# A change to a kernel

A Trainium2 kernel in raw Bass. Each change is traced through the code before it is run; then its result is given, and at the end why.

## The inputs

From the reference program:

~~~python
kernel_name = 'mk_decoder_preln_d2_seqx_r4_d5b6ad'
~~~

The reference program's inputs, by name, type and shape:

~~~text
x: float32 [4, 512, 256]
ctx_512: float32 [4, 1024, 128]
L0_attn_Wq: float32 [256, 256]
L0_attn_bq: float32 [256]
L0_attn_Wk: float32 [256, 256]
L0_attn_bk: float32 [256]
L0_attn_Wv: float32 [256, 256]
L0_attn_bv: float32 [256]
L0_xattn_Wk: float32 [256, 256]
L0_xattn_bk: float32 [256]
L0_xattn_Wq: float32 [256, 256]
L0_xattn_bq: float32 [256]
L0_xattn_Wv: float32 [256, 256]
L0_xattn_bv: float32 [256]
L0_xattn_Wck: float32 [128, 256]
L0_xattn_bck: float32 [256]
L0_xattn_Wcq: float32 [256, 256]
L0_xattn_bcq: float32 [256]
L0_xattn_Wcv: float32 [128, 256]
L0_xattn_bcv: float32 [256]
L0_xattn_Wp: float32 [256, 256]
L0_xattn_bp: float32 [256]
L0_ffn_weight: float32 [256, 256]
L0_ffn_bias: float32 [256]
L1_attn_W_qkv: float32 [256, 768]
L1_attn_b_qkv: float32 [768]
L1_attn_W_out: float32 [256, 256]
L1_attn_b_out: float32 [256]
L1_attn_w_sur: float32 [256]
L1_attn_b_sur: float32 []
L1_attn_threshold: float32 []
L1_xattn_ln1_g: float32 [256]
L1_xattn_ln1_b: float32 [256]
L1_xattn_ln2_g: float32 [256]
L1_xattn_ln2_b: float32 [256]
L1_xattn_a1_wq: float32 [16, 256, 32]
L1_xattn_a1_wk: float32 [16, 256, 32]
L1_xattn_a1_wv: float32 [16, 256, 32]
L1_xattn_a1_li1_w: float32 [512, 256]
L1_xattn_a1_li1_b: float32 [256]
L1_xattn_a1_lnx_g: float32 [256]
L1_xattn_a1_lnx_b: float32 [256]
L1_xattn_a1_lny_g: float32 [256]
L1_xattn_a1_lny_b: float32 [256]
L1_xattn_a1_ln3_g: float32 [256]
L1_xattn_a1_ln3_b: float32 [256]
L1_xattn_a1_li2_w: float32 [256, 1024]
L1_xattn_a1_li2_b: float32 [1024]
L1_xattn_a1_li3_w: float32 [1024, 256]
L1_xattn_a1_li3_b: float32 [256]
L1_xattn_a2_wq: float32 [16, 256, 32]
L1_xattn_a2_wk: float32 [16, 128, 32]
L1_xattn_a2_wv: float32 [16, 128, 32]
L1_xattn_a2_li1_w: float32 [512, 256]
L1_xattn_a2_li1_b: float32 [256]
L1_xattn_a2_lnx_g: float32 [256]
L1_xattn_a2_lnx_b: float32 [256]
L1_xattn_a2_lny_g: float32 [128]
L1_xattn_a2_lny_b: float32 [128]
L1_xattn_a2_ln3_g: float32 [256]
L1_xattn_a2_ln3_b: float32 [256]
L1_xattn_a2_li2_w: float32 [256, 1024]
L1_xattn_a2_li2_b: float32 [1024]
L1_xattn_a2_li3_w: float32 [1024, 256]
L1_xattn_a2_li3_b: float32 [256]
L1_ffn_Wg: float32 [256, 8]
L1_ffn_bg: float32 [8]
L1_ffn_W1: float32 [8, 256, 1024]
L1_ffn_b1: float32 [8, 1024]
L1_ffn_W2: float32 [8, 1024, 256]
L1_ffn_b2: float32 [8, 256]
~~~

## The kernel

This version passes the check below. Parts that the changes do not touch are left out, as marked.

~~~python
from contextlib import ExitStack, contextmanager
import concourse.bass as bass
from concourse import mybir
F32 = mybir.dt.float32
BF16 = mybir.dt.bfloat16
U32 = mybir.dt.uint32
ALU = mybir.AluOpType
ACT = mybir.ActivationFunctionType
AX = mybir.AxisListType
P = 128
B, T, C = 4, 512, 256
TC, CC = 1024, 128
QT, KT, CT = T // P, C // P, TC // P
H, J = 16, 4
HG, W = H // J, 32
D16 = C // H
BANK = 512
EPS = 1e-5
# ... lines 19 to 24 left out
def build(nc, dram, out):
    ctx = ExitStack()
    with ctx:
        ctx.enter_context(nc.allow_non_contiguous_dma(reason="bias vectors to columns, once"))
        psum = ctx.enter_context(nc.psum_tensor("psum", [P, 8, BANK], F32))
        x5 = nc.dram_tensor("x_after_layers", [B, P, QT, C], F32, kind="Internal").ap()
        ident = ctx.enter_context(nc.sbuf_tensor("ident", [P, P], F32))
        nhalf = ctx.enter_context(nc.sbuf_tensor("nhalf", [P, QT * QT], F32))
        b1c = ctx.enter_context(nc.sbuf_tensor("b1c", [P, NE, FT], F32))
# ... lines 34 to 40 left out
def stage(nc, tag, *names):
    with ExitStack() as s:
        sems = [s.enter_context(nc.semaphore(f"{tag}_{n}")) for n in names]
        with nc.Block() as block:
            yield (block, *sems)
        nums = sorted(x.num for x in sems)
        while nums:
            n = next((i for i, v in enumerate(nums) if v != nums[0] + i), len(nums))
            nc.all_engine_barrier(sems_to_clear=range(nums[0], nums[0] + n))
            nums = nums[n:]
def chained(eng, sem):
    count = [0]
    def then(ins):
        count[0] += 1
        ins.then_inc(sem, 1)
        eng.wait_ge(sem, count[0])
    return then
def norm_stats(nc, tag, src, stats, mv, rstd, eps_var, nhalf, n, sems):
    chain, var_ready, rstd_ready = sems
    def on_vector(dve, then, i=0, src=src, row=None):
# ... lines 61 to 78 left out
def decoder_layers(nc, es, dram, x5, psum, ident, nhalf, b1c):
    def sb(name, shape, dt=F32):
        return es.enter_context(nc.sbuf_tensor(name, shape, dt))
# ... lines 82 to 89 left out
    wBck = sb("wBck", [P, 1, 2 * C])
    wBv, wBcv = sb("wBv", [P, KT, C]), sb("wBcv", [P, 1, C])
    wBp = sb("wBp", [P, HG, C])
    colB, colQK = sb("colB", [P, 2, HG]), sb("colQK", [P, 4, HG])
# ... lines 94 to 102 left out
    R = {n: rows[:, i, :] for i, n in enumerate(
# ... lines 104 to 107 left out
    Ccol, at, column_of = {}, 0, {}
# ... lines 109 to 124 left out
    xh = x_pair[:, 0:2, :].rearrange("p a (b n) -> p (a b) n", n=C)
    xT = x_pair[:, 2:4, :]
    cT, cnT = c_pair[:, 0:1, :], c_pair[:, 1:2, :]
    yT = sb("yT", [P, HG, T])
    stack = sb("stack", [P, 16384], BF16)
# ... lines 130 to 136 left out
    stats, mv = sb("stats", [P, CT, 6]), sb("mv", [P, CT, 2])
    eps_var, rstd = sb("eps_var", [P, CT]), sb("rstd", [P, CT])
    small, inverse = sb("small", [P, 32]), sb("inverse", [P, QT * J])
    yT2 = yT[:, KT:2 * KT, :]
    work = stack[:, :].bitcast(F32)
    hT = work[:, 0:FT * T].rearrange("p (f n) -> p f n", f=FT)
    V = vbig[:, 0:QT * H * W].rearrange("p (k n) -> p k n", k=QT)
    Vc = vbig[:, :].rearrange("p (k n) -> p k n", k=CT)
# ... lines 145 to 150 stand in the diff
    def load_qkv(eng, i):
        if i == 0:
            for m, n in enumerate("qkv"):
                eng.dma_start(wA[:, :, m * C:(m + 1) * C],
                              dram[f"L0_attn_W{n}"].rearrange("(k p) n -> p k n", p=P)).then_inc(slot_loaded[i], 16)
            return
        for w, n in ((w1q, "wq"), (w1k, "wk"), (w1v, "wv")) if i == 1 else ((w2q, "wq"),):
# ... lines 158 to 164 left out
    context = prob[:, 0, :, :].rearrange("p a (t n) -> p (a t) n", n=CC)
    normed_context = prob[:, 1, :, :].rearrange("p a (t n) -> p (a t) n", n=CC)
    def load_context(eng, which):
        eng.dma_start(context[:, :, :], dram["ctx_512"][which].rearrange("o (t p) c -> p (o t) c", p=P)).then_inc(rows_in, 16)
# ... lines 169 to 180 left out
        then(dve.tensor_reduce(amax, s3, AX.X, ALU.max, apply_absolute_value=True))
# ... lines 182 to 198 left out
    amax, scale, rscale = (ob[:, i * 32:(i + 1) * 32] for i in range(3))
# ... lines 200 to 203 left out
    n_late = [0]
    with stage(nc, "start", "blanked", "cleared", "shaped", "zeroed", "linear_in", "small_in", "small_turned", "columns",
# ... lines 206 to 208 left out
        heads = [(w, dram[f"L0_xattn_{n}"].rearrange("(k p) n -> p k n", p=P), raw)
                 for w, n, raw in zip((wBq, wBk, wBcq, wBck), ("Wq", "Wk", "Wcq", "Wck"), unpadded)]
        n_small = len(column_of) + 7
        early_rows, late_rows = list(R.items())[:4], list(R.items())[4:]
        @block.sync
        def _(sp):
# ... lines 215 to 220 stand in the diff
            for w, source, raw in heads:
                sp.dma_start(raw[:, 0:w.shape[1], :], source).then_inc(raw_in, 16)
            late(wBv[:, :, :], dram["L0_xattn_Wv"].rearrange("(k p) n -> p k n", p=P))
            late(wBcv[:, :, :], dram["L0_xattn_Wcv"].rearrange("(k p) n -> p k n", p=P))
            sp.wait_ge(zeroed, 2)
            for dst, n in ((wBp, "L0_xattn_Wp"), (wDo, "L1_attn_W_out")):
# ... lines 227 to 239 left out
        def _(act):
# ... lines 241 to 243 left out
            for i, n in enumerate(("bv", "bcv", "bq", "bk", "bcq", "bck")):
                at_ = n_cols + i * HG
                places = yT[at_:at_ + HG, 0, 0:P].rearrange("g (j w) -> g j w", w=W)
                act.dma_start(places[:, :, 0:D16] if i < 2 else places[:, :, D16:W],
                              dram[f"L0_xattn_{n}"].rearrange("(g j d) -> g j d", j=J, d=D16)).then_inc(small_in, 16)
# ... lines 249 to 252 left out
            act.wait_ge(raw_in, 16 * len(heads))
# ... lines 254 to 258 left out
            for n, dst in late_rows:
                act.dma_start(dst, spread(dram[n])).then_inc(loads, 16)
# ... lines 261 to 264 left out
            act.copy(colQK[:, :, :].rearrange("p i g -> p (i g)"), psum[:, KT, n_cols + 2 * HG:n_rows]).then_inc(columns, 1)
# ... lines 266 to 324 left out
    def keep_running(pe, times, bank, at=3 * P):
        for _ in range(times):
            pe.matmul(psum[:, bank, at:at + P], ident[:, :], ident[:, :], start=True, stop=True, skip_group_check=True)
    def norm(tag, src, dst=None, turns=(), gain=None, n=QT, width=C, also=None, first=None, more=(), idle=(0, 0),
             beside=None):
        kts = width // P
        passes = [(src, dst, gain)] + list(more)
        jobs, before, loading = first or ((), None, None)
        names = ("dc", "var_ready", "rstd_ready", "normed", "turned", "raw_turned", "summed", "made",
                 "prepared", "pc", "beside_summed")
        with stage(nc, tag, *names) as (block, dc, var_ready, rstd_ready, normed, turned, raw_turned,
# ... lines 336 to 340 left out
                def _(sp):
                    loading(sp)
            @block.gpsimd
            def _(pool):
                if before is not None:
                    before(pool, chained(pool, pc))
                    pool.sem_inc(prepared, 1)
                for i in range(len(passes)):
                    on_pool(pool, i)
            @block.vector
            def _(dve):
# ... lines 352 to 361 left out
                for i, (src_, dst_, gain_) in enumerate(passes):
# ... lines 363 to 367 left out
                    for t in range(n):
                        ins = dve.tensor_scalar(dst_[:, t, :], src_[:, t, :], mv[:, t, 0:1], rstd[:, t:t + 1],
# ... lines 370 to 428 left out
    def products(tag, jobs, before=None, start_wait=None, storing=None):
        on = {"act": [j for j in jobs if j[0] == "act"], "dve": [j for j in jobs if j[0] == "dve"]}
# ... lines 431 to 454 left out
            def _(act):
                evacuate(act, "act")
            @block.vector
            def _(dve):
                if before is not None:
                    dve.wait_ge(prepared, 1)
                evacuate(dve, "dve")
            @block.gpsimd
            def _(pool):
                if before is not None:
                    before(pool, chained(pool, pc))
                    pool.sem_inc(prepared, 1)
            if storing is not None:
                @block.sync
                def _(sp):
                    for t in range(QT):
                        sp.wait_ge(dve_free, t + 1)
                        storing(sp, t).then_inc(stored, 16)
                    sp.wait_ge(stored, 16 * QT)
# ... lines 474 to 507 left out
        kts, halves, scale = n_keys // P, n_keys // BANK, W ** -0.5
# ... lines 509 to 553 left out
        before = list(range(n_before))
# ... lines 555 to 822 left out
    def narrow_heads(tag, q, k, v, V, n_keys, QTg, KTg, MQ, MK, causal=False, add=None, ready=0):
        (wq, bq, srcQ), (wk, bk, srcK), wv = q, k, v
        kts, halves, scale = n_keys // P, n_keys // BANK, D16 ** -0.5
# ... lines 826 to 872 left out
        before = list(range(n_before))
# ... lines 874 to 898 left out
        with stage(nc, tag, "projected", "taken", "split_by_pool", "stored", "placed_a", "placed_b", "measured", "freed",
# ... lines 900 to 1045 left out
            def _(act):
# ... lines 1047 to 1052 left out
                for i, (kind, g, h) in enumerate(jobs):
# ... lines 1054 to 1064 left out
                    bias = (bq if kind == "q" else bk)[:, g:g + 1]
# ... lines 1066 to 1074 left out
                for n, (g, kt) in enumerate(steps):
                    q0 = first_query(kt)
                    for p in range(2):
# ... lines 1078 to 1081 left out
                        act.activation(prob[:, i % 4, :, q0:T], psum[:, 2 * p:2 * p + 2, q0:T], ACT.Exp,
                                       scale=scale).then_inc(exped, 1)
# ... lines 1084 to 1102 left out
            def _(dve):
# ... lines 1104 to 1130 left out
                dve.memset(V[:, :, :].rearrange("p t (h w) -> p (t h) w", w=W)[:, :, D16:W], 1.0).then_inc(pads_one, 1)
# ... lines 1132 to 1152 left out
    def invert(dve, g, gathered, inverted):
        dve.wait_ge(gathered, g + 1)
        dve.reciprocal(inverse[:, :], psum[:, 6 + g % 2, 0:QT * J]).then_inc(inverted, 1)
# ... lines 1156 to 1164 left out
    def divide(dve, then, g, spread_in, divided, g0=0, add=None):
        bank = psum[:, 6 + g % 2, :]
        dve.wait_ge(spread_in, g + 1)
        if add is None:
            dve.tensor_tensor(yT[:, g0 + g, :], ob[:, :], bank, ALU.mult).then_inc(divided, 1)
        else:
            then(dve.tensor_tensor(ob[:, :], ob[:, :], bank, ALU.mult))
            dve.scalar_tensor_tensor(yT[:, g0 + g, :], ob[:, :], add[:, g0 + g:g0 + g + 1],
                                     yT[:, g0 + g, :], ALU.add, ALU.add).then_inc(divided, 1)
        dve.wait_ge(divided, g + 1)
    e = Shared()
    e.Ccol, e.R, e.ROWS, e.V, e.Vc, e.add_rows, e.amax = \
        Ccol, R, ROWS, V, Vc, add_rows, amax
    e.whole_heads, e.stack, e.colQK, e.nhalf, e.minus_one = whole_heads, stack, colQK, nhalf, minus_one
    e.keep_running = keep_running
    e.narrow_heads, e.avg, e.bA, e.bD, e.cT, e.cnT, e.colB = \
        narrow_heads, avg, bA, bD, cT, cnT, colB
    e.dram, e.hT, e.ident, e.into_rows, e.load_qkv = \
        dram, hT, ident, into_rows, load_qkv
# ... lines 1184 to 1189 stand in the diff
        load_kv, kv_loaded, a2_stored, a2_terms, a2_keys, a2_values
    e.parts2, e.prob, e.products, e.psum,  e.quantise, e.stats, e.hide_below = \
        parts2, prob, products, psum, quantise, stats, hide_below
    e.q_stack, e.rs, e.rscale, e.scal, e.scale, e.slot_loaded, e.sm, e.small = \
        q_stack, rs, rscale, scal, scale, slot_loaded, sm, small
    e.vbig, e.w1k, e.w1q, e.w1v, e.w2k = \
        vbig, w1k, w1q, w1v, w2k
    e.w2q, e.w2v, e.wA, e.wBck, e.wBcq, e.wBcv, e.wBk = \
# ... lines 1198 to 1200 left out
    e.w_li2, e.w_li3, e.w_sur, e.work, e.x, e.x5, e.xT = \
        w_li2, w_li3, w_sur, work, x, x5, xT
    e.xa, e.xh, e.xo, e.yT, e.yT2 = \
# ... lines 1204 to 1206 left out
    e.loads, e.n_late = loads, n_late[0]
    e.x_pair, e.c_all, e.vbig_all, e.prob_all, e.parts_all = x_pair, c_all, vbig_all, prob_all, parts_all
    with nc.Fori(0, B, hint_back_edge=True) as b:
        batch(e, b)
    with stage(nc, "after", "unused") as (block, _u):
        @block.sync
# ... lines 1213 to 1226 stand in the diff
                 [(xT, Ccol[a1 + "lnx_g"], Ccol[a1 + "lnx_b"]), (yT2, Ccol[a1 + "lny_g"], Ccol[a1 + "lny_b"])])
    work, stack = e.work, e.stack
    e.whole_heads("e1", (e.w1q, xT), (e.w1k, yT2), e.w1v, e.V, T,
                  work[:, 0:2048].rearrange("p (g n) -> p g n", g=HG), work[:, 2048:4096].rearrange("p (g n) -> p g n", g=HG),
                  stack[:, 8192:12288].rearrange("p (s j n) -> p s j n", s=2, j=J),
                  stack[:, 12288:16384].rearrange("p (s j n) -> p s j n", s=2, j=J),
# ... lines 1233 to 1243 left out
    mlp_unit(e, 2, xa, storing=lambda sp, t: sp.dma_start(x5[:, t, :], xa[:, t, :]), following=following)
# ... lines 1245 to 1249 left out
def twice_normed(e, first, gain, turns):
    nc, psum, ident, x, xh, xa = e.nc, e.psum, e.ident, e.x, e.xh, e.xa
    stats, mv, eps_var, rstd = e.stats, e.mv, e.eps_var, e.rstd
    jobs, row, _none = first
    N = 2 * P
    HALVES = ((0, 1), (2, 3))
    with stage(nc, "Do", "prepared", "joined", "added", "dc", "var_ready", "rstd_ready", "normed", "turned") as (
            block, prepared, joined, added, dc, var_ready, rstd_ready, normed, turned):
        @block.tensor
        def _(pe):
# ... lines 1260 to 1263 left out
            for h in range(2):
                e.keep_running(pe, (24, 14)[h], 3)
                pe.wait_ge(normed, 2 * h + 2)
# ... lines 1267 to 1273 left out
        def _(act):
            for h in range(2):
                act.wait_ge(turned, h + 1)
                for target, g, b_ in turns:
                    for k in range(KT):
                        act.activation(target[:, k, h * N:(h + 1) * N], psum[:, h, k * N:(k + 1) * N], ACT.Identity,
                                       bias=b_[:, k:k + 1], scale=g[:, k:k + 1])
        @block.gpsimd
        def _(pool):
            for t in range(QT):
                pool.tensor_tensor(x[:, t, :], x[:, t, :], row, ALU.add).then_inc(prepared, 1)
            for h in range(2):
                s = slice(2 * h, 2 * h + 2)
                for i in range(2):
                    pool.wait_ge(var_ready, 2 * h + i + 1)
                    pool.tensor_tensor(rstd[:, s], eps_var[:, s], e.nhalf[:, 0:2], ALU.pow).then_inc(rstd_ready, 1)
        @block.vector
        def _(dve):
            then = chained(dve, dc)
            def join(t):
                dve.wait_ge(joined, t + 1)
                dve.wait_ge(prepared, t + 1)
                jobs[t][1](dve, psum[:, 4 + t, 0:C]).then_inc(added, 1)
                dve.wait_ge(added, t + 1)
                return dve.bn_stats(stats[:, t, :], x[:, t, :])
            def variance(h, factor, shift):
                for t in HALVES[h]:
                    last = dve.bn_aggr(mv[:, t, :], stats[:, t, :])
                then(last)
                s = slice(2 * h, 2 * h + 2)
                dve.tensor_scalar(eps_var[:, s], mv[:, s, 1], factor, shift, ALU.mult, ALU.add).then_inc(var_ready, 1)
            def both_norms(h):
# ... lines 1306 to 1309 left out
                dve.wait_ge(rstd_ready, 2 * h + 1)
# ... lines 1311 to 1318 left out
            def normalise(h):
                dve.wait_ge(rstd_ready, 2 * h + 2)
                for t in HALVES[h]:
                    dve.tensor_scalar(xh[:, t, :], xa[:, t, :], mv[:, t, 0:1], rstd[:, t:t + 1],
                                      ALU.subtract, ALU.mult).then_inc(normed, 1)
# ... lines 1324 to 1333 left out
def mlp_unit(e, i, target, storing=None, then_norms=None, following=None):
    nc, psum, ident, R, Ccol = e.nc, e.psum, e.ident, e.R, e.Ccol
    a = f"L1_xattn_a{i}_"
    w_li1, xo, xa, xh, xT, hT, yT = e.w_li1[i - 1], e.xo, e.xa, e.xh, e.xT, e.hT, e.yT
    stats, mv, eps_var, rstd = e.stats, e.mv, e.eps_var, e.rstd
    ln3_g, ln3_b, li2_b = Ccol[a + "ln3_g"], Ccol[a + "ln3_b"], Ccol[a + "li2_b"]
    N = 2 * P
    HALVES = ((0, 1), (2, 3))
# ... lines 1342 to 1344 left out
    FALL = (2, 3, 4, 5)
# ... lines 1346 to 1352 left out
    with stage(nc, f"u{i}", "prepared", "joined", "added", "dc", "var_ready", "rstd_ready", "normed", "turned", "xT_in",
# ... lines 1354 to 1357 left out
        def _(sp):
            if i == 2:
                load_mlp(e, sp, 2)
            else:
                sp.dma_start(e.work[:, 4096:8192], e.a2_keys).then_inc(keys_in, 16)
                sp.dma_start(e.vbig[:, :], e.a2_values).then_inc(stored, 16)
                for g in range(1, HG):
                    sp.wait_ge(split, g)
                    sp.dma_start(e.a2_terms[g - 1].rearrange("i p n -> p i n"), terms[:, g - 1, :, :]).then_inc(stored, 16)
                sp.wait_ge(stored, 16 * HG)
            if storing is not None:
                e.load_context(sp, following)
                sp.wait_ge(spare, 2)
# ... lines 1371 to 1378 stand in the diff
                for k in range(HG):
                    if k == HG - 1:
                        pe.wait_ge(yT_in, t + 1)
                    last = pe.matmul(psum[:, t, 0:C], yT[:, k, t * P:(t + 1) * P], w_li1[:, k, :],
                                     start=(k == 0), stop=(k == HG - 1))
                last.then_inc(joined, 1)
            def turn(h, round_, bank):
                pe.wait_ge(normed, QT * round_ + 2 * h + 2)
# ... lines 1387 to 1391 left out
            def rise(h, f):
                m = h * FT + f
                if m in (2, 3):
                    pe.wait_ge(added, m - 1)
# ... lines 1396 to 1418 left out
            pe.wait_ge(added, QT)
# ... lines 1420 to 1432 left out
        def _(act):
            act.preload_act_table_set("gelu_and_others")
            def take(h, round_, bank):
                act.wait_ge(turned, 2 * round_ + h + 1)
                g, b_ = outs[round_]
                for k in range(KT):
                    act.activation(xT[:, k, queries(h)], psum[:, bank, k * N:(k + 1) * N], ACT.Identity,
                                   bias=b_[:, k:k + 1], scale=g[:, k:k + 1]).then_inc(xT_in, 1)
# ... lines 1441 to 1444 left out
            for m in range(2 * FT):
# ... lines 1446 to 1451 left out
                act.activation(hT[:, f, queries(h)], psum[:, RISE[m % 4], 0:N], ACT.Gelu,
                               bias=li2_b[:, f:f + 1]).then_inc(acted, 1)
# ... lines 1454 to 1457 left out
        def _(pool):
# ... lines 1459 to 1467 left out
            for h in range(2):
                pool.wait_ge(normed, 2 * h + 2)
                for n, part in enumerate(parts):
                    for t in HALVES[h]:
                        p_ = part[:, t, :] if len(part.shape) == 3 else part
                        ins = pool.tensor_tensor(xo[:, t, :], xo[:, t, :], p_, ALU.add)
                    then(ins)
                pool.sem_inc(spare, 1)
            if i == 1:
                for g in range(1, HG):
                    pool.wait_ge(rounded, g)
                    pool.tensor_tensor(terms[:, g - 1, 1, :], keys[:, g, :], terms[:, g - 1, 0, :],
                                       ALU.subtract).then_inc(split, 1)
# ... lines 1481 to 1485 left out
        def _(dve):
            then = chained(dve, dc)
            def join(t):
                dve.wait_ge(joined, t + 1)
                dve.wait_ge(prepared, t + 1)
                dve.tensor_tensor(xo[:, t, :], psum[:, t, 0:C], xo[:, t, :], ALU.add).then_inc(added, 1)
                dve.wait_ge(added, t + 1)
                return dve.bn_stats(stats[:, t, :], xo[:, t, :])
            def variance(h):
                for t in HALVES[h]:
                    last = dve.bn_aggr(mv[:, t, :], stats[:, t, :])
                then(last)
                s = slice(2 * h, 2 * h + 2)
                dve.tensor_scalar(eps_var[:, s], mv[:, s, 1], EPS, None, ALU.add).then_inc(var_ready, 1)
            def normalise(n, h, src):
                dve.wait_ge(rstd_ready, n)
                for t in HALVES[h]:
                    dve.tensor_scalar(xh[:, t, :], src[:, t, :], mv[:, t, 0:1], rstd[:, t:t + 1],
                                      ALU.subtract, ALU.mult).then_inc(normed, 1)
            for t in range(QT):
                part = slice(t * P, (t + 1) * P)
                dve.reciprocal(e.rs[:, part], psum[:, 7, part]).then_inc(inverted, 1)
# ... lines 1508 to 1517 left out
            for h in range(2):
                dve.wait_ge(spare, h + 1)
                for t in HALVES[h]:
                    dve.wait_ge(fallen, t + 1)
                    ins = dve.tensor_tensor(target[:, t, :], psum[:, FALL[t], 0:C], xo[:, t, :], ALU.add)
                    ins.then_inc(done, 1)
# ... lines 1524 to 1530 left out
                dve.wait_ge(rstd_ready, 3 + 2 * h)
# ... lines 1532 to 1534 left out
                for t in HALVES[h]:
                    last = dve.scalar_tensor_tensor(xa[:, t, :], xa[:, t, :], rstd[:, t:t + 1], bias_row, ALU.mult, ALU.add)
                then(last)
                for t in HALVES[h]:
                    last = dve.bn_stats(stats[:, t, :], xa[:, t, :])
                then(last)
# ... lines 1541 to 1550 stand in the diff
    mv = e.scr[:, 32:32 + 2 * QT].rearrange("p (t s) -> p t s", s=2)
# ... lines 1552 to 1560 stand in the diff
            for t in range(CT):
                last = pe.transpose(psum[:, 6 + t // 4, t % 4 * P:(t % 4 + 1) * P], context[:, t, :], ident[:, :])
            last.then_inc(raw_turned, 1)
            e.keep_running(pe, 2, 5)
            for h in range(2):
                pe.wait_ge(normed, 2 * h + 2)
# ... lines 1567 to 1571 left out
            pe.wait_ge(e.slot_loaded[0], 48)
            for i, (t, n0, n) in enumerate(parts):
                if i >= 4:
                    pe.wait_ge(taken, i - 3)
                pe.wait_ge(xT_in, t // 2 + 1)
                for k in range(KT):
# ... lines 1578 to 1598 stand in the diff
                s = slice(2 * h, 2 * h + 2)
                pool.wait_ge(var_ready, h + 1)
                pool.tensor_tensor(rstd[:, s], eps_var[:, s], e.nhalf[:, 0:2], ALU.pow).then_inc(rstd_ready, 1)
            pool.wait_ge(var_ready, 3)
            pool.tensor_tensor(e.rstd[:, 0:CT], e.eps_var[:, 0:CT], e.nhalf[:, 0:CT], ALU.pow).then_inc(rstd_ready, 1)
        @block.vector
        def _(dve):
            then = chained(dve, dc)
            def variance(h):
                for t in HALVES[h]:
                    last = dve.bn_stats(stats[:, t, :], x[:, t, :])
                then(last)
                for t in HALVES[h]:
                    last = dve.bn_aggr(mv[:, t, :], stats[:, t, :])
                then(last)
                s = slice(2 * h, 2 * h + 2)
                dve.tensor_scalar(eps_var[:, s], mv[:, s, 1], EPS, None, ALU.add).then_inc(var_ready, 1)
            def normalise(h):
                dve.wait_ge(rstd_ready, h + 1)
                for t in HALVES[h]:
                    dve.tensor_scalar(xh[:, t, :], x[:, t, :], mv[:, t, 0:1], rstd[:, t:t + 1],
                                      ALU.subtract, ALU.mult).then_inc(normed, 1)
            def take(i):
                t, n0, n = parts[i]
                dve.wait_ge(summed, i + 1)
                dve.tensor_tensor(qkv[:, t, n0:n0 + n], psum[:, 2 + i % 4, 0:n], e.bA[:, n0:n0 + n], ALU.add).then_inc(taken, 1)
            def normalise_context(t):
# ... lines 1626 to 1632 stand in the diff
            normalise(0)
            normalise(1)
            for t in range(CT):
                last = dve.bn_stats(e.stats[:, t, :], context[:, t, :])
            then(last)
            for t in range(CT):
                last = dve.bn_aggr(e.mv[:, t, :], e.stats[:, t, :])
            then(last)
            dve.tensor_scalar(e.eps_var[:, 0:CT], e.mv[:, 0:CT, 1], EPS, None, ALU.add).then_inc(var_ready, 1)
            for i in range(len(parts)):
                take(i)
                if i >= 1 and i < 5:
# ... lines 1645 to 1653 stand in the diff
    qAT, kAT = qkT[:, 0:KT, :], qkT[:, KT:2 * KT, :]
    klT = e.work[:, 2048:2048 + KT * L].rearrange("p (k n) -> p k n", k=KT)
    k2T = e.work[:, 2304:2304 + QT * L].rearrange("p (t n) -> p t n", t=QT)
# ... lines 1657 to 1675 stand in the diff
        def _(sp):
            sp.wait_ge(e.loads, 16 * e.n_late)
            e.load_kv(sp)
# ... lines 1679 to 1794 stand in the diff
                   stack[:, 12288:16384].rearrange("p (s j n) -> p s j n", s=2, j=J), causal=True)
# ... lines 1796 to 1802 stand in the diff
    e.norm("Bo", x, xh, first=first)
    sc = [e.vbig[:, i * QT * C:(i + 1) * QT * C].rearrange("p (t n) -> p t n", t=QT) for i in range(3)]
    keys = e.work[:, 4096:8192].rearrange("p (g n) -> p g n", g=HG)
    values = e.work[:, 0:4096].rearrange("p (t n) -> p t n", t=CT)
    jobs = [("k", g, h) for g in range(HG) for h in range(2)] + [("v", t, 0) for t in range(CT)]
    with stage(nc, "Cq", "dc", "quant", "turned", "projected", "taken") as (
            block, dc, quant, turned, projected, taken):
        @block.sync
        def _(sp):
            sp.wait_ge(taken, 2 * HG)
            sp.dma_start(e.a2_keys, e.work[:, 4096:8192]).then_inc(e.a2_stored, 16)
            sp.wait_ge(taken, len(jobs))
            sp.dma_start(e.a2_values, e.work[:, 0:4096]).then_inc(e.a2_stored, 16)
        @block.vector
        def _(dve):
            then = chained(dve, dc)
            e.quantise(dve, then, xh[:, :, :], QT, *sc, e.amax, e.scale, e.rscale)
            dve.sem_inc(quant, 1)
# ... lines 1821 to 1839 left out
        def _(act):
            for i, (kind, g, h) in enumerate(jobs):
                act.wait_ge(projected, i + 1)
                bank = psum[:, 2 + i % 4, :]
                if kind == "v":
                    act.copy(values[:, g, :], bank).then_inc(taken, 1)
                    continue
                act.copy(keys[:, g, h * BANK:(h + 1) * BANK], bank).then_inc(taken, 1)
# ... lines 1848 to 1850 left out
def hyperbolic_attention(e, first):
    nc, psum, x, V, ident, xo, xT = e.nc, e.psum, e.x, e.V, e.ident, e.xo, e.xT
# ... lines 1853 to 1968 left out
        def _(sp):
            e.load_qkv(sp, 1)
# ... lines 1971 to 2188 left out
NTL, TL = B * T * 2 // 256 + NE - 1, 256
def mixture(nc, es, dram, x5, out, psum, ident, nhalf, b1c):
    def sb(name, shape, dt=F32):
        return es.enter_context(nc.sbuf_tensor(name, shape, dt))
    NT = B * QT
# ... lines 2194 to 2219 left out
    stats, mv = sb("mstats", [P, NT, 6]), sb("mmv", [P, NT, 2])
    eps_var, rstd = sb("mev", [P, NT]), sb("mrstd", [P, NT])
# ... lines 2222 to 2236 left out
        def _(sp):
            for b in range(B):
                sp.dma_start(xs[:, b * QT:(b + 1) * QT, :], x5[b]).then_inc(batch_in[b], 16)
            sp.dma_start(wg[:, :, :], dram["L1_ffn_Wg"].rearrange("(k p) n -> p k n", p=P)).then_inc(in_, 16)
            sp.dma_start(bg[:, :], dram["L1_ffn_bg"].partition_broadcast(P)).then_inc(in_, 16)
            sp.dma_start(b2s[:, :], dram["L1_ffn_b2"]).then_inc(in_, 16)
            sp.wait_ge(in_, 16 * 3)
# ... lines 2244 to 2276 left out
            def normalise(b):
                dve.wait_ge(rstd_ready, b + 1)
                for t in range(b * QT, (b + 1) * QT):
                    dve.tensor_scalar(xn[0][:, t, 0:C], xs[:, t, :], mv[:, t, 0:1], rstd[:, t:t + 1],
                                      ALU.subtract, ALU.mult).then_inc(normed, 1)
# ... lines 2282 to 2398 left out
        def _(act):
            act.wait_ge(ready, 1)
            act.activation(ex[:, :, :], lg[:, :, :], ACT.Exp).then_inc(exped, 1)
            for i in range(4):
                act.wait_ge(turned, i + 1)
                act.copy(combT[:, i * T:(i + 1) * T], psum[0:NE, i, :]).then_inc(exped, 1)
# ... lines 2405 to 2423 left out
        def _(pool):
            pool.wait_ge(placed, 1)
            pool.wait_ge(cleared, n_cleared)
            for t in range(NT):
                for i in range(2):
                    pool.indirect_dma_start(out=x_sorted[:, :], out_offset=bass.IndirectOffsetOnAxis(
                        ap=pos[:, i, t:t + 1], axis=0), in_=xn[i][:, t, :], in_offset=None).then_inc(sent, 16)
# ... lines 2431 to 2470 left out
        def _(pool):
            for t in range(NTL):
                for a in range(halves):
                    pool.wait_ge(yready, halves * t + a + 1)
                    pool.indirect_dma_start(out=y_rows[:, :], out_offset=bass.IndirectOffsetOnAxis(
                        ap=xg[:, t % XS, a, C + 1:C + 2].bitcast(U32), axis=0), in_=yg[:, t % 2, a, :],
                        in_offset=None).then_inc(y_out[t % 2], 16)
# ... lines 2478 to 2574 left out
~~~

## The check

Each version is built for the chip and then run in the instruction-level simulator with its race detector on. The run must end, and the outputs must be finite and agree with the reference within bounds. A version can fail by a data race, a semaphore race, a deadlock, NaN or inf, wrong values, a read of memory that it has not written, or a refusal by the build. The simulator fills memory that was never written with NaN and refuses most reads of bytes that still belong to an earlier tile.

## Change 1, to the kernel above

~~~diff
--- before.py
+++ after.py
@@ -145,6 +145,7 @@
     pm = xh[:, :, :].rearrange("p a (b n) -> p a b n", b=2)
     loads = es.enter_context(nc.semaphore("params_loaded"))
     rows_in = es.enter_context(nc.semaphore("rows_in"))
+    rows_out = es.enter_context(nc.semaphore("rows_out"))
     slot_loaded = [es.enter_context(nc.semaphore(f"slot_loaded{i}")) for i in range(3)]
     kv_loaded, a2_stored = (es.enter_context(nc.semaphore(n)) for n in ("kv_loaded", "a2_stored"))
     mlp_loaded = es.enter_context(nc.semaphore("mlp_loaded"))
@@ -215,6 +216,7 @@
             def late(dst, src):
                 sp.dma_start(dst, src).then_inc(loads, 16)
                 n_late[0] += 1
+            sp.sem_inc(rows_out, 16 * QT)
             sp.dma_start(xa[:, 0:KT, :], dram["L0_ffn_weight"].rearrange("(k p) n -> p k n", p=P)).then_inc(linear_in, 16)
             load_x(sp, slice(0, 1))
             load_qkv(sp, 0)
@@ -1184,6 +1186,7 @@
     e.mlp_loaded, e.nc, e.norm, e.ob, e.gather_sums, e.invert, e.spread_inverses, e.divide, e.identb = \
         mlp_loaded, nc, norm, ob, gather_sums, invert, spread_inverses, divide, identb
     e.mv, e.eps_var, e.rstd = mv, eps_var, rstd
+    e.rows_out = rows_out
     e.rows_in, e.load_x, e.load_context, e.context, e.normed_context, e.scr = \
         rows_in, load_x, load_context, context, normed_context, scr
     e.load_kv, e.kv_loaded, e.a2_stored, e.a2_terms, e.a2_keys, e.a2_values = \
@@ -1213,14 +1216,15 @@
         def _(sp):
             sp.wait_ge(slot_loaded[0], 48)
             sp.wait_ge(rows_in, 32)
+            sp.wait_ge(rows_out, 16 * QT)
 def batch(e, b):
     nc, dram, psum, R, Ccol, ident = e.nc, e.dram, e.psum, e.R, e.Ccol, e.ident
     x, xh, xa, xo, xT, yT2, yT = e.x, e.xh, e.xa, e.xo, e.xT, e.yT2, e.yT
     one = bass.ds(b, 1)
     following = bass.ds((b + 1) & (B - 1), 1)
     a2 = "L1_xattn_a2_"
-    beginning(e, (Ccol[a2 + "lny_g"], Ccol[a2 + "lny_b"]))
-    landmark_attention(e)
+    beginning(e)
+    landmark_attention(e, (Ccol[a2 + "lny_g"], Ccol[a2 + "lny_b"]))
     last_products = hyperbolic_attention(e, fp6_linear(e, standard_attention(e)))
     a1 = "L1_xattn_a1_"
     twice_normed(e, last_products, (R["L1_xattn_ln1_g"], R["L1_xattn_ln1_b"]),
@@ -1371,8 +1375,7 @@
                 e.load_x(sp, following)
                 for t in range(QT):
                     sp.wait_ge(done, t + 1)
-                    storing(sp, t).then_inc(stored, 16)
-                sp.wait_ge(stored, 16 * QT)
+                    storing(sp, t).then_inc(e.rows_out, 16)
         @block.tensor
         def _(pe):
             def join(t):
@@ -1541,10 +1544,10 @@
                 variance(h)
                 normalise(4 + 2 * h, h, xa)
     clear(nc, e.mlp_loaded)
-def beginning(e, affine):
+def beginning(e):
     nc, psum, ident, x, xh, xT = e.nc, e.psum, e.ident, e.x, e.xh, e.xT
     qkv = e.vbig[:, 0:QT * 3 * C].rearrange("p (t n) -> p t n", t=QT)
-    context, cn, cT, cnT = e.context, e.normed_context, e.cT, e.cnT
+    context, cn, cT = e.context, e.normed_context, e.cT
     N = 2 * P
     HALVES = ((0, 1), (2, 3))
     stats = e.scr[:, 0:6 * QT].rearrange("p (t s) -> p t s", s=6)
@@ -1552,9 +1555,12 @@
     eps_var, rstd = e.scr[:, 48:48 + QT], e.scr[:, 64:64 + QT]
     parts = [(t, n0, n) for t in range(QT) for n0, n in ((0, 2 * C), (2 * C, C))]
     with stage(nc, "front", "dc", "var_ready", "rstd_ready", "normed", "turned", "xT_in", "summed", "taken",
-               "raw_turned", "raw_in", "cn_made", "cn_turned") as (
+               "raw_turned") as (
             block, dc, var_ready, rstd_ready, normed, turned, xT_in, summed, taken,
-            raw_turned, raw_in, cn_made, cn_turned):
+            raw_turned):
+        @block.sync
+        def _(sp):
+            sp.wait_ge(e.rows_out, 16 * QT)
         @block.tensor
         def _(pe):
             pe.wait_ge(e.rows_in, 32)
@@ -1578,21 +1584,14 @@
                     last = pe.matmul(psum[:, 2 + i % 4, 0:n], xT[:, k, t * P:(t + 1) * P], e.wA[:, k, n0:n0 + n],
                                      start=(k == 0), stop=(k == KT - 1))
                 last.then_inc(summed, 1)
-            pe.wait_ge(raw_in, 1)
-            pe.wait_ge(cn_made, CT)
-            for t in range(CT):
-                last = pe.transpose(psum[:, 6 + t // 4, t % 4 * P:(t % 4 + 1) * P], cn[:, t, :], ident[:, :])
-            last.then_inc(cn_turned, 1)
+            e.keep_running(pe, 4, 1)
         @block.scalar
         def _(act):
             act.wait_ge(raw_turned, 1)
-            act.copy(cT.rearrange("p k (a n) -> p (k a) n", n=BANK), psum[:, 6:8, :]).then_inc(raw_in, 1)
+            act.copy(cT.rearrange("p k (a n) -> p (k a) n", n=BANK), psum[:, 6:8, :])
             for h in range(2):
                 act.wait_ge(turned, h + 1)
                 act.copy(xT[:, :, h * N:(h + 1) * N], psum[:, h, :].rearrange("p (k n) -> p k n", k=KT)).then_inc(xT_in, 1)
-            act.wait_ge(cn_turned, 1)
-            act.activation(cnT.rearrange("p k (a n) -> p (k a) n", n=BANK), psum[:, 6:8, :], ACT.Identity,
-                           bias=affine[1][:, 0:1], scale=affine[0][:, 0:1])
         @block.gpsimd
         def _(pool):
             for h in range(2):
@@ -1626,7 +1625,7 @@
                 if t == 0:
                     dve.wait_ge(rstd_ready, 3)
                 dve.tensor_scalar(cn[:, t, :], context[:, t, :], e.mv[:, t, 0:1], e.rstd[:, t:t + 1],
-                                  ALU.subtract, ALU.mult).then_inc(cn_made, 1)
+                                  ALU.subtract, ALU.mult)
             dve.wait_ge(e.rows_in, 32)
             variance(0)
             variance(1)
@@ -1645,9 +1644,10 @@
                     normalise_context(2 * i - 2)
                     normalise_context(2 * i - 1)
     nc.all_engine_barrier(sems_to_clear=range(e.rows_in.num, e.slot_loaded[0].num + 1))
-def landmark_attention(e):
-    nc, psum, x, ident = e.nc, e.psum, e.x, e.ident
+def landmark_attention(e, affine):
+    nc, psum, x, xh, xT, ident = e.nc, e.psum, e.x, e.xh, e.xT, e.ident
     L = 64
+    N = 2 * P
     qkv = e.vbig[:, 0:QT * 3 * C].rearrange("p (t n) -> p t n", t=QT)
     k3 = e.yT[:, 0:2, :].rearrange("p a (t n) -> p (a t) n", n=C)
     qkT = e.work[:, 0:4 * T].rearrange("p (a n) -> p a n", a=4)
@@ -1657,19 +1657,23 @@
     mid = e.work[0:L, 2560:2560 + C]
     k1T = e.work[0:L, 3072:3072 + T]
     mxq, sums = e.small[:, 0:8], e.small[:, 8:16]
+    stats, mv, eps_var, rstd = e.stats, e.mv, e.eps_var, e.rstd
     context_keys = e.context_keys
     parts_of_keys = [(g, h) for g in range(HG) for h in range(TC // BANK)]
-    BY_DVE = range(2, 6)
+    KEY_BANK = (0, 1, 2, 3, 4, 5, 6, 1)
     HALVES = ((0, 1), (2, 3))
+    late_values = [CT - 4 + i for i in range(4)]
     def key_part(i):
         g, h = parts_of_keys[i]
         return context_keys[:, g, h * BANK:(h + 1) * BANK]
     def key_bias(i):
         g = parts_of_keys[i][0]
         return e.colQK[:, 3, g:g + 1]
-    with stage(nc, "Asm", "keyed", "keys_by_act", "keys_by_dve", "maxed", "exped", "dc", "soft", "turned", "copied", "lm", "lm_in", "k2",
-               "k2_in", "k1_in", "md", "md_in", "fin") as (
-            block, keyed, keys_by_act, keys_by_dve, maxed, exped, dc, soft, turned, copied, lm, lm_in, k2, k2_in, k1_in, md, md_in, fin):
+    with stage(nc, "Asm", "keyed", "keys_by_act", "keys_by_dve", "maxed", "exped", "dc", "soft", "turned", "copied", "lm", "lm_in",
+               "k2", "k2_in", "k1", "k1_in", "md", "md_in", "fin", "added", "var_ready", "rstd_ready", "normed", "x_turned",
+               "cn_turned", "valued") as (
+            block, keyed, keys_by_act, keys_by_dve, maxed, exped, dc, soft, turned, copied, lm, lm_in,
+            k2, k2_in, k1, k1_in, md, md_in, fin, added, var_ready, rstd_ready, normed, x_turned, cn_turned, valued):
         def half(t, i):
             return qkv[:, t, i * C:(i + 1) * C]
         @block.sync
@@ -1679,116 +1683,179 @@
         @block.vector
         def _(dve):
             then = chained(dve, dc)
-            for t in range(QT):
-                ins = dve.tensor_reduce(mxq[:, 2 * t:2 * t + 2],
-                                        qkv[:, t, 0:2 * C].rearrange("p (i n) -> p i n", i=2), AX.X, ALU.max,
-                                        negate=True)
-            ins.then_inc(maxed, 1)
-            for i in BY_DVE:
+            def take_key(i):
                 dve.wait_ge(keyed, i + 1)
-                dve.tensor_scalar(key_part(i), psum[:, i, :], key_bias(i), None, ALU.add).then_inc(keys_by_dve, 1)
-            dve.wait_ge(exped, 8)
-            then(dve.reciprocal(sums, sums))
-            for t in range(QT):
-                for i in range(2):
-                    ins = dve.tensor_scalar(half(t, i), half(t, i), sums[:, 2 * t + i:2 * t + i + 1], None, ALU.mult)
-                ins.then_inc(soft, 1)
+                dve.tensor_scalar(key_part(i), psum[:, KEY_BANK[i], :], key_bias(i), None, ALU.add).then_inc(keys_by_dve, 1)
+            def divide(h):
+                dve.wait_ge(exped, 4 * h + 4)
+                s = slice(4 * h, 4 * h + 4)
+                then(dve.reciprocal(sums[:, s], sums[:, s]))
+                for t in HALVES[h]:
+                    for i in range(2):
+                        ins = dve.tensor_scalar(half(t, i), half(t, i), sums[:, 2 * t + i:2 * t + i + 1], None, ALU.mult)
+                    ins.then_inc(soft, 1)
+            def join(t):
+                dve.wait_ge(fin, t + 1)
+                dve.tensor_tensor(x[:, t, :], psum[:, t, 0:C], x[:, t, :], ALU.add).then_inc(added, 1)
+            def variance(h):
+                for t in HALVES[h]:
+                    dve.wait_ge(added, t + 1)
+                    last = dve.bn_stats(stats[:, t, :], x[:, t, :])
+                then(last)
+                for t in HALVES[h]:
+                    last = dve.bn_aggr(mv[:, t, :], stats[:, t, :])
+                then(last)
+                s = slice(2 * h, 2 * h + 2)
+                dve.tensor_scalar(eps_var[:, s], mv[:, s, 1], EPS, None, ALU.add).then_inc(var_ready, 1)
+            def normalise(h):
+                dve.wait_ge(rstd_ready, h + 1)
+                for t in HALVES[h]:
+                    dve.tensor_scalar(xh[:, t, :], x[:, t, :], mv[:, t, 0:1], rstd[:, t:t + 1],
+                                      ALU.subtract, ALU.mult).then_inc(normed, 1)
+            for h in range(2):
+                for t in HALVES[h]:
+                    ins = dve.tensor_reduce(mxq[:, 2 * t:2 * t + 2],
+                                            qkv[:, t, 0:2 * C].rearrange("p (i n) -> p i n", i=2), AX.X, ALU.max,
+                                            negate=True)
+                ins.then_inc(maxed, 1)
+            take_key(0)
+            divide(0)
+            take_key(1)
+            divide(1)
+            take_key(4)
+            take_key(5)
+            dve.wait_ge(lm, 1)
+            dve.tensor_copy(klT, psum[:, 7, 0:KT * L].rearrange("p (k n) -> p k n", k=KT)).then_inc(lm_in, 1)
             dve.wait_ge(soft, QT)
             for t in range(QT):
                 ins = dve.tensor_tensor(k3[:, t, :], half(t, 1), half(t, 2), ALU.mult)
             then(ins)
-            dve.wait_ge(lm, 1)
-            dve.tensor_copy(klT, psum[:, 4, 0:KT * L].rearrange("p (k n) -> p k n", k=KT)).then_inc(lm_in, 1)
             dve.wait_ge(k2, 1)
             dve.tensor_copy(k2T, psum[:, 5, 0:QT * L].rearrange("p (t n) -> p t n", t=QT)).then_inc(k2_in, 1)
             dve.wait_ge(md, 1)
             dve.tensor_copy(mid, psum[0:L, 7, 0:C]).then_inc(md_in, 1)
-            for t in range(QT):
-                dve.wait_ge(fin, t + 1)
-                dve.tensor_tensor(x[:, t, :], psum[:, t, 0:C], x[:, t, :], ALU.add)
+            join(0)
+            join(1)
+            variance(0)
+            join(2)
+            join(3)
+            variance(1)
+            normalise(0)
+            normalise(1)
+        @block.gpsimd
+        def _(pool):
+            for h in range(2):
+                s = slice(2 * h, 2 * h + 2)
+                pool.wait_ge(var_ready, h + 1)
+                pool.tensor_tensor(rstd[:, s], eps_var[:, s], e.nhalf[:, 0:2], ALU.pow).then_inc(rstd_ready, 1)
         @block.scalar
         def _(act):
             def take_key(i):
                 act.wait_ge(keyed, i + 1)
-                act.activation(key_part(i), psum[:, i, :], ACT.Identity, bias=key_bias(i)).then_inc(keys_by_act, 1)
-            take_key(0)
-            take_key(1)
-            act.wait_ge(maxed, 1)
-            for t in range(QT):
+                act.activation(key_part(i), psum[:, KEY_BANK[i], :], ACT.Identity, bias=key_bias(i)).then_inc(keys_by_act, 1)
+            def copy_turned(h):
+                act.wait_ge(turned, h + 1)
+                act.copy(qkT[:, :, h * N:(h + 1) * N],
+                         psum[:, 2 * h:2 * h + 2, :].rearrange("p b (c n) -> p (b c) n", n=N)).then_inc(copied, 1)
+            for h in range(2):
+                act.wait_ge(maxed, h + 1)
+                for t in HALVES[h]:
+                    for i in range(2):
+                        c = 2 * t + i
+                        act.activation(half(t, i), half(t, i), ACT.Exp, bias=mxq[:, c:c + 1],
+                                       accum_out=sums[:, c:c + 1]).then_inc(exped, 1)
+            take_key(2)
+            take_key(3)
+            copy_turned(0)
+            copy_turned(1)
+            take_key(6)
+            act.wait_ge(k1, 1)
+            act.copy(k1T, psum[0:L, 0, 0:T]).then_inc(k1_in, 1)
+            take_key(7)
+            act.wait_ge(cn_turned, 1)
+            act.activation(e.cnT.rearrange("p k (a n) -> p (k a) n", n=BANK), psum[:, 6:8, :], ACT.Identity,
+                           bias=affine[1][:, 0:1], scale=affine[0][:, 0:1])
+            for a in range(2):
+                act.wait_ge(valued, a + 1)
                 for i in range(2):
-                    c = 2 * t + i
-                    act.activation(half(t, i), half(t, i), ACT.Exp, bias=mxq[:, c:c + 1],
-                                   accum_out=sums[:, c:c + 1]).then_inc(exped, 1)
-            take_key(6)
-            take_key(7)
+                    act.copy(e.Vc[:, late_values[2 * a + i], :].rearrange("p (h w) -> p h w", w=W)[:, :, 0:D16],
+                             psum[:, 4 + a, i * C:(i + 1) * C].rearrange("p (h w) -> p h w", w=D16))
             for h in range(2):
-                act.wait_ge(turned, h + 1)
-                act.copy(qkT[:, :, h * 2 * P:(h + 1) * 2 * P],
-                         psum[:, 2 * h:2 * h + 2, :].rearrange("p b (c n) -> p (b c) n", n=2 * P)).then_inc(copied, 1)
-            act.wait_ge(k2, 1)
-            act.copy(k1T, psum[0:L, 6, 0:T]).then_inc(k1_in, 1)
+                act.wait_ge(x_turned, h + 1)
+                act.copy(xT[:, :, h * N:(h + 1) * N], psum[:, h, :].rearrange("p (k n) -> p k n", k=KT))
         @block.tensor
         def _(pe):
-            for i, (g, h) in enumerate(parts_of_keys):
-                pe.matmul(psum[:, i, :], e.wBck[:, 0, g * P:(g + 1) * P], e.cT[:, 0, h * BANK:(h + 1) * BANK],
+            def key(i):
+                g, h = parts_of_keys[i]
+                pe.matmul(psum[:, KEY_BANK[i], :], e.wBck[:, 0, g * P:(g + 1) * P], e.cT[:, 0, h * BANK:(h + 1) * BANK],
                           start=True, stop=True).then_inc(keyed, 1)
-            pe.wait_ge(keys_by_act, 2)
-            e.keep_running(pe, 4, 0)
+            for i in range(6):
+                key(i)
+            pe.wait_ge(keys_by_dve, 2)
             for h in range(2):
                 if h:
-                    pe.wait_ge(keys_by_dve, 2)
+                    pe.wait_ge(keys_by_act, 2)
                 for t in HALVES[h]:
                     pe.wait_ge(soft, t + 1)
                     for i in range(2):
                         for k in range(KT):
-                            c = k * 2 * P + t % 2 * P
+                            c = k * N + t % 2 * P
                             last = pe.transpose(psum[:, 2 * h + i, c:c + P],
                                                 qkv[:, t, i * C + k * P:i * C + (k + 1) * P], ident[:, :])
                 last.then_inc(turned, 1)
-                if h == 0:
-                    pe.wait_ge(keys_by_dve, 3)
                 for t in HALVES[h]:
                     for k in range(KT):
-                        last = pe.matmul(psum[:, 4, k * L + 16 * t:k * L + 16 * t + 16],
+                        last = pe.matmul(psum[:, 7, k * L + 16 * t:k * L + 16 * t + 16],
                                          qkv[:, t, C + k * P:C + (k + 1) * P], e.avg[:, :],
                                          start=(t == 0 and k == 0), stop=True, skip_group_check=True)
             last.then_inc(lm, 1)
+            key(6)
             pe.wait_ge(keys_by_dve, 4)
-            pe.wait_ge(keys_by_act, 4)
             pe.wait_ge(lm_in, 1)
             pe.wait_ge(copied, 2)
-            for k in range(KT):
-                pe.matmul(psum[0:L, 6, :], klT[:, k, :], qAT[:, k, :], start=(k == 0), stop=(k == KT - 1))
             for t in range(QT):
                 for k in range(KT):
                     last = pe.matmul(psum[:, 5, t * L:(t + 1) * L], kAT[:, k, t * P:(t + 1) * P], klT[:, k, :],
                                      start=(t == 0 and k == 0), stop=(k == KT - 1), skip_group_check=True)
             last.then_inc(k2, 1)
+            for k in range(KT):
+                last = pe.matmul(psum[0:L, 0, :], klT[:, k, :], qAT[:, k, :], start=(k == 0), stop=(k == KT - 1))
+            last.then_inc(k1, 1)
             pe.wait_ge(k2_in, 1)
             for t in range(QT):
                 last = pe.matmul(psum[0:L, 7, 0:C], k2T[:, t, :], k3[:, t, :], start=(t == 0), stop=(t == QT - 1))
             last.then_inc(md, 1)
+            key(7)
             pe.wait_ge(md_in, 1)
             pe.wait_ge(k1_in, 1)
             for t in range(QT):
+                if t == 1:
+                    pe.wait_ge(keys_by_act, 4)
                 pe.matmul(psum[:, t, 0:C], k1T[:, t * P:(t + 1) * P], mid, start=True, stop=True).then_inc(fin, 1)
+            pe.wait_ge(keys_by_act, 3)
+            for t in range(CT):
+                last = pe.transpose(psum[:, 6 + t // 4, t % 4 * P:(t % 4 + 1) * P], e.normed_context[:, t, :], ident[:, :])
+            last.then_inc(cn_turned, 1)
+            pe.wait_ge(e.loads, 16 * e.n_late)
+            for a in range(2):
+                for i in range(2):
+                    t = late_values[2 * a + i]
+                    last = pe.matmul(psum[:, 4 + a, i * C:(i + 1) * C], e.cT[:, 0, t * P:(t + 1) * P], e.wBcv[:, 0, :],
+                                     start=True, stop=True)
+                last.then_inc(valued, 1)
+            pe.wait_ge(added, QT)
+            e.keep_running(pe, 3, 3)
+            for h in range(2):
+                pe.wait_ge(normed, 2 * h + 2)
+                for k in range(KT):
+                    for t in HALVES[h]:
+                        c = k * N + t % 2 * P
+                        last = pe.transpose(psum[:, h, c:c + P], xh[:, t, k * P:(k + 1) * P], ident[:, :])
+                last.then_inc(x_turned, 1)
+            e.keep_running(pe, 4, 3)
 def standard_attention(e):
     x, xT, V, Vc = e.x, e.xT, e.V, e.Vc
-    work, stack, colQK, psum = e.work, e.stack, e.colQK, e.psum
-    ready = 2
-    def late_values(pe, summed):
-        for a in range(ready):
-            for i in range(2):
-                last = pe.matmul(psum[:, 4 + a, i * C:(i + 1) * C], e.cT[:, 0, (CT - 2 * ready + 2 * a + i) * P:(CT - 2 * ready + 2 * a + i + 1) * P],
-                                 e.wBcv[:, 0, :], start=True, stop=True)
-            last.then_inc(summed, 1)
-    def take_late_values(act, summed):
-        for a in range(ready):
-            act.wait_ge(summed, a + 1)
-            for i in range(2):
-                act.copy(Vc[:, CT - 2 * ready + 2 * a + i, :].rearrange("p (h w) -> p h w", w=W)[:, :, 0:D16],
-                         psum[:, 4 + a, i * C:(i + 1) * C].rearrange("p (h w) -> p h w", w=D16))
-    e.norm("n2", x, e.xh, turns=[(xT, None, None)], idle=(8, 5), beside=(late_values, take_late_values))
+    work, stack, colQK = e.work, e.stack, e.colQK
     e.narrow_heads("Ba", (e.wBq, colQK[:, 0, :], xT), (e.wBk, colQK[:, 1, :], xT), e.wBv, V, T,
                    work[:, 0:2048].rearrange("p (g n) -> p g n", g=HG), work[:, 2048:4096].rearrange("p (g n) -> p g n", g=HG),
                    stack[:, 8192:12288].rearrange("p (s j n) -> p s j n", s=2, j=J),
@@ -1796,7 +1863,7 @@
     e.narrow_heads("Bca", (e.wBcq, colQK[:, 2, :], xT), (e.wBck, colQK[:, 3, :], e.cT), e.wBcv, Vc, TC,
                    work[:, 0:2048].rearrange("p (g n) -> p g n", g=HG), e.context_keys,
                    stack[:, 12288:16384].rearrange("p (s j n) -> p s j n", s=2, j=J),
-                   stack[:, 4096:12288].rearrange("p (s j n) -> p s j n", s=2, j=J), add=e.colB[:, 0, :], ready=ready)
+                   stack[:, 4096:12288].rearrange("p (s j n) -> p s j n", s=2, j=J), add=e.colB[:, 0, :], ready=2)
     return e.into_rows(x, x, e.yT, e.wBp), e.add_rows(x, e.R["L0_xattn_bp"]), lambda sp: load_mlp(e, sp, 1)
 def fp6_linear(e, first):
     nc, psum, x, xh = e.nc, e.psum, e.x, e.xh
~~~

### Trace

1. Hunks in order.
 - Hunks 1, 3: new semaphore `rows_out`, allocated between `rows_in` and `slot_loaded`, exported on `e`.
 - Hunk 2: `sp.sem_inc(rows_out, 16 * QT)` in the start stage.
 - Hunk 4: a final wait on `rows_out`; the affine pair moves to `landmark_attention`.
 - Hunk 5: u2 stores of `xa` count on `rows_out`, with no wait there.
 - Hunks 6–9: the front stage drops cn turning and `raw_in`, `cn_made`, `cn_turned`; SP waits on `rows_out`; PE gets `keep_running(pe, 4, 1)`.
 - Hunks 10–12: Asm gets a new key bank map, half-wise softmax, `k1` in bank 0, landmarks in bank 7, cn turning, late values and the n2 norm.
 - Hunks 12–13: `standard_attention` loses "n2"; `ready=2` is passed directly.

2. `rows_out` counting. Trip 0: SP adds 64 in start and front waits for 64. The existing `sems_to_clear=range(e.rows_in.num, e.slot_loaded[0].num + 1)` then spans `rows_in`, `rows_out`, `slot_loaded[0]`, because the allocation was inserted between them. Later u2 issues four stores of 16, giving 64, and the next front waits for 64 and clears again. After trip 3 the "after" stage waits for 64. Each clear follows a wait for the full count, and increments resume only after that barrier. The Trainium skill says a DMA semaphore must be 0 at its first DMA use and that only the full count means all data landed. The seed of 64 is cleared before the first store, and every wait takes the whole 64.

3. Can `xa` be rewritten while a u2 store is in flight? Each store follows `done`. In SBUF the front lines printed write `scr`, `xh`, `xT`, `vbig`, `cT`, `cn`, `e.stats`, `e.mv`, `e.eps_var` and `e.rstd`, none named `xa`; `xh` and `xT` are `x_pair`. Where `xa` and `scr` are declared is left out. The front SP wait with the stage barrier precedes every later stage. `x5` is read in mixture, after the last wait.

4. Front without `raw_in`. It guarded PE overwriting banks 6 and 7 before ACT read them; that overwrite moved to Asm, past the barrier. `cT` and `cn` are likewise read only after it. `keep_running` on bank 1 columns 384:512: could ACT still be reading bank 1 for `xT`? Parts with t=2,3 wait `xT_in` 2, which is that copy's completion, so bank 1 is free. The nine names and nine targets agree.

5. Asm key counts. PE issues keys 0..5 into banks 0..5, then 6 into bank 6, then 7 into bank 1, so `keyed` reaches i+1 in order. DVE takes 0, 1, 4, 5 (counts 1..4); ACT takes 2, 3, 6, 7 (1..4). PE's `keys_by_dve` 2 frees banks 0, 1; `keys_by_act` 2 frees 2, 3; `keys_by_dve` 4 frees 4, 5; `keys_by_act` 3 frees 6; 4 frees bank 1 of key 7. Each value means the intended reads. The stage's 25 names match the 25 unpacked targets in order.

6. Softmax halves. h=0: DVE reduces t=0,1 and `maxed` is 1; ACT exponentiates those rows into sums 0:4 while DVE reduces t=2,3. The rows and columns are disjoint. `divide(0)` waits `exped` 4 and `divide(1)` waits 8; `then` covers each reciprocal. `soft` rises 1, 2, 3, 4 and PE waits t+1.

7. Deadlock test. DVE: key 0, divide 0 (ACT's first four exps), key 1, divide 1 (all eight), keys 4, 5, then `lm`. ACT: eight exps, keys 2, 3, then `turned`. PE reaches h=0 after key 1 and h=1 after ACT key 3. Then `lm`, key 6, `lm_in`, `copied` 2 and `k2`; ACT has copied before waiting for key 6. PE issues `k1` before waiting `k2_in`, `md` before key 7, then waits `md_in` and `k1_in`. ACT takes key 6, copies k1, then takes key 7. No engine waits for something behind its own wait.

8. Bank reuse.
 - Bank 7: landmarks, released by `lm_in`; mid, released by `md_in`; then cn turning.
 - Bank 5: key 5, then k2 after `keys_by_dve` 4, then late values after `k2_in`.
 - Bank 0: turned q, k1 after `copied` 2, product 0 after `k1_in`, `xh` turning after `added` 4.
 - Bank 1: key 7 after `copied` 2, product 1 after `keys_by_act` 4, `xh` turning after `added` 4.
 - Bank 3: product 3, then `keep_running` after `added` 4; nobody reads that filler.
 - Bank 6: key 6, then cn after `keys_by_act` 3. ACT reads 6:8 after `cn_turned`, and PE does not return there.
 The landmark and k2 groups start only on the first matmul of their bank. By the skill's PSUM page that clears the bank's bits, so other columns first overwrite. The late values' second start clears bits only, and nothing accumulates afterwards.

9. Do late values trample live qkv? `Vc` rows 4..7 occupy vbig 2048..4095; qkv occupies 0..3071, so row 4 overlaps t=2 from 2048 and t=3, and row 5 overlaps t=3. This overlap became concurrent with the stage. The last qkv readers are PE's transposes and landmark matmuls and DVE's `k3` products. DVE runs `then(ins)` on k3 before `k2_in` and `md_in`; PE waits both before the late matmuls that raise `valued`. The skill says matmuls complete in program order, so PE's own reads are past too. ACT writes only after `valued`, hence after every reader. Ba's `V` is vbig 0..2047 and leaves these rows alone.

10. Moved reads. `wBcv` is loaded through `late`; PE now waits `e.loads` for all late loads itself, since the SP wait alone would not order it inside the stage. `normed_context` is `prob[:, 1]`, now live through Asm. Could `context_keys` lie there? Its declaration is left out, but Ba rewrites all four prob slots with exps while `context_keys` must survive until Bca, so the two cannot share. `cnT` is `c_pair` 1 and `cT` is `c_pair` 0: disjoint while PE reads `cT`.

11. The norm in Asm. join(0), join(1), variance(0) give `var_ready` 1; joins 2, 3 and variance(1) give 2. Pool writes rstd 0:2 and 2:4 from SBUF operands; DVE normalises after `rstd_ready` 1 and 2. `added` is waited before each `bn_stats`. `normed` 2 and 4 release the transposes, and `x_turned` 1 and 2 release ACT's copies into `xT` in the same layout as front's. No gain or bias was in "n2", so the values stay equal.

12. Forecast. No fault was found in the counts, banks or aliases traced. The riskiest new access is ACT's `Vc` write over qkv bytes, closed by `then(ins)` on k3 with PE's waits on `k2_in` and `md_in` before `valued`. The residue is the unseen placement of `xa` against front's scratch. A pass is expected.

Verdict before the run: it passes the check (chance of passing: 87 in 100).

### Result

The version passed the check.

## Why change 1 passed

A near version failed with a data race:

~~~text
RaceCondition: Single-core race (core 0)
READ(wBcv) without proper synchronization with prior op WRITE(wBcv) that updates params_loaded to 32, but this READ only waited on params_loaded >= 0. The prior op is SDMA packets on HWDGE queue of SP (qSPDynamicHW) engines 0,1,2,3,4,5,6,7,8,9,10,11,12,13,14,15 (#10 on engine 0).
Prior Instruction I-63 :  SP DMACopy out=[dt.float32@wBcv_set:[[256, 128], [1, 256]]] in=[dt.float32@in_L0_xattn_Wcv_set:[[256, 128], [1, 256]]] queue=qSPDynamicHW mode=Copy oob_is_err=True cce_op=AluOpType.bypass single_packet=False ant_dge_precooked=True  update:S[params_loaded]+=16
[cut]
~~~

From that version to this one:

~~~diff
--- before.py
+++ after.py
@@ -1837,4 +1837,5 @@
                 last = pe.transpose(psum[:, 6 + t // 4, t % 4 * P:(t % 4 + 1) * P], e.normed_context[:, t, :], ident[:, :])
             last.then_inc(cn_turned, 1)
+            pe.wait_ge(e.loads, 16 * e.n_late)
             for a in range(2):
                 for i in range(2):
~~~

The tight place is PE's read of `wBcv`. The change moves the late-value matmuls out of the removed `e.norm("n2", ...)` call and into the "Asm" stage. Before the move they ran after the end of "Asm". In that stage SP executes `sp.wait_ge(e.loads, 16 * e.n_late)`, and the barrier at the stage's end passed the order on to every engine. Inside "Asm" that SP wait orders nothing on PE, because each engine has its own instruction stream.

The change therefore gives PE its own wait, `pe.wait_ge(e.loads, 16 * e.n_late)`, placed before the loop that reads `e.wBcv[:, 0, :]`.

The near version differs by exactly this line. Its message names a READ of `wBcv` against the SP DMA that raises `params_loaded` to 32, with the reader having waited only for `>= 0`. The 32 fits the code: `late` loads `wBv` first and `wBcv` second, 16 each. The message does not print the reading instruction; likely it is the first late-value matmul on PE.

The deciding rule comes from the code and the message: a wait on one engine covers another only across a barrier or a semaphore. The Trainium skill's overview of the architecture agrees that engines synchronize only through semaphores.

On a chip. No chip run of this version is shown, and a pass in the simulator leaves that open.

The trace in hindsight. Step 10 decided it: it saw that "the SP wait alone would not order it inside the stage" and named PE's own wait. Step 12 ranked ACT's `Vc` write over the qkv bytes as riskiest. That order is sound, but the only failing run at hand concerns `wBcv`. 

Some points rested on lines left out: the placement of `xa` in step 3 and of `context_keys` in step 10, which was inferred. Step 10 also took `16 * e.n_late` as covering all late loads, although the printed `late_rows` loads raise `loads` too and no printed line counts them in `n_late`. The pass shows that none of these broke the simulated run.

To carry over. When a change moves a read of DMA-loaded data from a later stage into the stage where another engine waits for that load, check that the reading engine now has, before the first read, its own wait on the load's full count or on a semaphore raised after the other engine's wait.
